# A change to a kernel

A Trainium2 kernel in raw Bass. Each change is traced through the code before it is run; then its result is given, and at the end why.

## The inputs

From the reference program:

~~~python
kernel_name = 'mk_conv_seq_d2_conv_nchw512_r2_0c22c0'
~~~

The reference program's inputs, by name, type and shape:

~~~text
x: float32 [4, 256, 32, 32]
L0_conv_Wb: float32 [256, 256]
L0_conv_Wc: float32 [256, 256]
L0_conv_Wd: float32 [256, 256]
L0_conv_gamma: float32 [1]
L1_conv_gamma: float32 [256]
L1_conv_beta: float32 [256]
L1_conv_wq: float32 [256, 256]
L1_conv_bq: float32 [256]
L1_conv_wk: float32 [256, 256]
L1_conv_bk: float32 [256]
L1_conv_wv: float32 [256, 256]
L1_conv_bv: float32 [256]
L1_conv_wp: float32 [256, 256]
L1_conv_bp: float32 [256]
~~~

## The kernel

This version passes the check below. Parts that the changes do not touch are left out, as marked.

~~~python
from contextlib import ExitStack
import concourse.bass as bass
from concourse import mybir
F32 = mybir.dt.float32
F32R = mybir.dt.float32r
ALU = mybir.AluOpType
ACT = mybir.ActivationFunctionType
AX_X = mybir.AxisListType.X
P = 128
IMAGES = 4
C = 256
KT = C // P
N = 1024
H = 512
NT = N // P
HEADS = 4
HD = C // HEADS
PAIRS = HEADS // 2
GROUP = C // 32
EPS = 1e-5
QSCALE = HD ** -0.5
T0_IMAGE = NT
T1_IMAGE = HEADS * NT
T1_BASE = IMAGES * T0_IMAGE
LAG = 2
FIRST_A = ["a0", "a1", "a2", "a3"]
TAIL0 = ["av0", "t6", "av1", "t7", "y0", "y1", "av2", "next_a0", "av3", "next_a1",
         "y2", "next_a2", "y3", "next_a3"]
TAIL0_LAST = ["av0", "t6", "next_qk0", "av1", "t7", "next_qk1", "y0", "y1", "av2", "next_qk2",
              "av3", "next_qk3", "y2", "next_qk4", "y3", "next_qk5"]
LAYER0 = [n for n in TAIL0 if n not in ("t6", "t7")]
LAYER0_LAST = ["gn0", "gn1"] + [n for n in TAIL0_LAST if n not in ("t6", "t7")]
STEPS1 = {
    0: ["qk6"], 1: ["v0"], 2: ["qk7"], 3: ["v1"], 4: ["v2"], 5: ["v3"],
    6: [("prev_out2", 0, 2)], 7: [("prev_out2", 1, 2)], 8: [("prev_out3", 0, 2)], 9: [("prev_out3", 1, 2)],
    10: ["first_gn0"], 12: ["first_gn1"],
    21: ["next_qk0"], 22: ["out0"], 23: ["next_qk1"], 24: [("out1", 0, 2)],
    25: [("out1", 1, 2), ("next_qk2", 0, 2)], 26: [("next_qk2", 1, 2)], 27: ["next_qk3"],
    29: ["next_qk4"], 30: [("next_qk5", 0, 2)], 31: [("next_qk5", 1, 2)],
}
AV_PARTS = 4
for step in range(T1_IMAGE):
    head_half = (step // AV_PARTS - 1) % 8
    av = ("prev_" if step < AV_PARTS else "") + f"av{head_half}"
    STEPS1.setdefault(step, []).append((av, step % AV_PARTS, AV_PARTS))
STEPS1_ALL = [g for step in range(T1_IMAGE) for g in STEPS1[step]]
LAYER1 = [g if isinstance(g, str) else g[0] for g in STEPS1_ALL if isinstance(g, str) or g[1] == g[2] - 1]
PAIR_ENDS = ["prev_av7", "av1", "av3", "av5"]
EPILOGUE = ["prev_av7", "prev_out2", "prev_out3"]
STEP_EPILOGUE = [("prev_out2", 0, 2), "prev_av7", ("prev_out2", 1, 2), "prev_out3"]
NORM_STEPS0 = [3, 4, 5, 6]
NORM_STEPS1 = [7, 10, 13, 16]
X_HALVES = 2
XT_PARTS = 4
XT_STEPS = [2, 3, 4, 5]
class Plan:
    def __init__(self, names, base, parity, first=False, last=False, ring=True):
        self.names = [n for n in names if not (first and n.startswith("prev_"))
                      and not (last and n.startswith("next_"))
                      and (first or not n.startswith("first_"))]
        self.base, self.parity, self.first, self.last, self.ring = base, parity, first, last, ring
    def has(self, name):
        return name in self.names
    def number(self, name):
        return self.base + self.names.index(name)
    def bank(self, name):
        if not self.ring:
            is_av = [n for n in self.names[self.names.index(name):] if "av" in n]
            if name in is_av or not is_av:
                return int(name[-1]) % 2
            return 1 - int(is_av[0][-1]) % 2
        return (self.parity + self.names.index(name)) % 2
    def before(self, name):
        if self.ring:
            return self.number(name) - 2
        same = [n for n in self.names[:self.names.index(name)] if self.bank(n) == self.bank(name)]
        if same:
            return self.number(same[-1])
        return self.base - (2 if name == "prev_av7" else 1)
    def until(self, name, kinds):
        return sum(n.removeprefix("prev_").removeprefix("next_").removeprefix("first_").startswith(kinds)
                   for n in self.names[:self.names.index(name) + 1])
PLAN_FIRST_A = Plan(FIRST_A, KT, KT)
# ... lines 84 to 90 left out
BASE_EPILOGUE = BASE1_LAST + len(PLAN1_LAST.names)
PLAN_EPILOGUE = Plan(EPILOGUE, BASE_EPILOGUE, BASE_EPILOGUE, ring=False)
def plan0(i, last=False):
    return Plan(LAYER0_LAST if last else LAYER0, BASE0 + len(LAYER0) * i, BASE0)
def plan1(i):
    if isinstance(i, int) and i == 0:
        return PLAN1_FIRST
    if isinstance(i, int) and i == IMAGES - 1:
        return PLAN1_LAST
    return Plan(LAYER1, BASE1_MID + GROUPS1 * (i - 1), BASE1_MID, ring=False)
EXP_CREDIT = 2
TRANS_CREDIT = 4
SPLIT_CREDIT = 2
GROUP_CREDIT = 6
EVAC_CREDIT = 2
FREE_CREDIT = 1
BQ, BK, BV, BP, GNW, GNB, GAMMA = 0, 2, 4, 6, 8, 10, 12
NVEC = 13
GN_SETS = [(0, IMAGES - 1), (IMAGES - 1, IMAGES)]
WEIGHTS = ["b", "c", "d", "q", "k", "v", "p"]
LATER_WEIGHTS = WEIGHTS[2:]
def products(his, los):
    (ah, bh), (al, bl) = his, los
    return [(ah, bh), (al, bh), (ah, bl)]
def build(nc, x, xT, weights, vecs, out):
    y_dram = nc.dram_tensor("y_scratch", (IMAGES, KT, P, N), F32, kind="Internal").ap()
    ctx = ExitStack()
    with ctx:
        def sb(name, shape, dt=F32, scope=ctx):
            return scope.enter_context(nc.sbuf_tensor(name, shape, dt))
        def sem(name):
            return ctx.enter_context(nc.semaphore(name))
# ... lines 123 to 174 left out
        qk = sb("qk", [P, 2, 2, H], F32R)
        v_st = sb("v_st", [P, NT, HEADS, 2, HD], F32R)
        o_sum = sb("o_sum", [P, 2, H])
        o_hi = sb("o_hi", [P, KT, H], F32R)
        o_lo = sb("o_lo", [P, KT, H], F32R)
        y_res = sb("y_res", [P, 2, H])
        scores = ctx.enter_context(nc.psum_tensor("scores", [P, 2, N], F32))
        trans = ctx.enter_context(nc.psum_tensor("trans", [P, 2, H], F32))
        acc = ctx.enter_context(nc.psum_tensor("acc", [P, 2, H], F32))
# ... lines 184 to 221 left out
        o_part = sem("o_part")
        o_high = sem("o_high")
        o_split = sem("o_split")
        yres_loaded = sem("yres_loaded")
        out_stored = sem("out_stored")
        pool_steps = sem("pool_steps")
        CHUNK_DMA = 4 * 16
        QK_IMAGE = 4 * CHUNK_DMA
        def image_groups(step):
            return [g if isinstance(g, str) else g[0] for g in step
                    if isinstance(g, str) or g[1] == g[2] - 1]
        def flat(ap):
            return ap.rearrange("p a b -> p (a b)")
        def pt_block(buf, half_slot, t, h):
            return buf[:, half_slot, 4 * h:4 * h + 4, (t % 4) * P:(t % 4 + 1) * P]
        def xT_part(buf, s):
            n, size = XT_STEPS.index(s), NT // XT_PARTS
            return buf[:, n * size:(n + 1) * size, :].rearrange("p a b -> p (a b)")
        def qk_bias(r):
            return vec[:, BK + r // 4:BK + r // 4 + 1] if r % 4 >= 2 else bq8[:, r // 4:r // 4 + 1]
        block = ctx.enter_context(nc.Block())
        @block.sync
        def _(sp):
# ... lines 245 to 248 left out
            def load_x(i):
                for half in range(X_HALVES):
                    cols = slice(half * H, (half + 1) * H)
                    sp.dma_start(x_raw[:, :, cols], x[i, :, :, cols].rearrange("k p n -> p k n")).then_inc(x_loaded[half], 16)
# ... lines 253 to 256 left out
            def evacuated(plan, name):
                sp.wait_ge(acc_evac, EVAC_CREDIT + plan.number(name) + 1)
            def restack(plan, name):
                r = int(name[-1])
                pair, is_k, half, slot = r // 4, r % 4 >= 2, r % 2, r % 2
                cols = slice(half * H, (half + 1) * H)
                evacuated(plan, name)
                for n in range(2):
                    head, rows = 2 * pair + n, slice(n * HD, (n + 1) * HD)
                    for u in range(2):
                        if is_k:
                            dst, src = k_st[u * HD:(u + 1) * HD, :, head, cols], qk[rows, slot, :, :]
                        else:
                            dst, src = q_st[u * HD:(u + 1) * HD, head, cols], qk[rows, slot, u, :]
                        sp.dma_start(dst.bitcast(F32), src.bitcast(F32)).then_inc(qk_stacked[slot], 16)
            def load_y(i):
                sp.dma_start(y_in[:, :, :, :], y_dram[i].rearrange("k p (a n) -> p k a n", a=2)).then_inc(y_loaded, 16)
# ... lines 274 to 296 left out
            def load_residual(i, half):
                sp.wait_ge(out_stored, FREE_CREDIT + 64 * i + 32 * half)
                for o in range(2):
                    sp.dma_start(y_res[:, o, :], y_dram[i, o, :, half * H:(half + 1) * H]).then_inc(yres_loaded, 16)
            def store(plan, name, i):
                n = int(name[-1])
                evacuated(plan, name)
                sp.dma_start(out[i, n % 2, :, (n // 2) * H:(n // 2 + 1) * H], y_res[:, n % 2, :]).then_inc(out_stored, 16)
            def image1(i):
                plan = plan1(i)
                restack(plan, "qk6")
                if plan.first:
                    sp.wait_ge(y_stored, FREE_CREDIT + IMAGES * 64)
                restack(plan, "qk7")
                if not plan.last:
                    sp.wait_ge(h_split, 4 * i + 4)
                    load_y(i + 1)
                if not plan.first:
                    store(plan, "prev_out2", i - 1)
                    store(plan, "prev_out3", i - 1)
                load_residual(i, 0)
                for name in plan.names:
                    if name.startswith("next_qk"):
                        restack(plan, name)
                    elif name.startswith("out"):
                        store(plan, name, i)
                load_residual(i, 1)
# ... lines 324 to 331 left out
        def _(pool):
            pool.sem_inc(o_split, FREE_CREDIT)
            nc.gpsimd.memset(ident[:, :], 0.0).then_inc(consts_ready, 1)
            nc.gpsimd.memset(gavg[:, :], 1.0 / GROUP).then_inc(consts_ready, 1)
            pool.wait_ge(consts_ready, 2)
            nc.gpsimd.affine_select(out=ident[:, :], in_=ident[:, :], compare_op=ALU.not_equal, fill=1.0,
                                    base=0, pattern=[[-1, P]], channel_multiplier=1).then_inc(consts_ready, 1)
            groups = gavg[:, :].rearrange("p (g c) -> p g c", c=GROUP)
            nc.gpsimd.affine_select(out=groups, in_=groups, compare_op=ALU.is_ge, fill=0.0, base=0,
                                    pattern=[[-GROUP, P // GROUP], [0, GROUP]], channel_multiplier=1).then_inc(consts_ready, 1)
            nc.gpsimd.memset(minus_half[:, :, :], -0.5).then_inc(consts_ready, 1)
            pool.wait_ge(consts_ready, 5)
            nc.gpsimd.affine_select(out=groups, in_=groups, compare_op=ALU.is_ge, fill=0.0, base=GROUP - 1,
                                    pattern=[[GROUP, P // GROUP], [0, GROUP]], channel_multiplier=-1).then_inc(consts_ready, 1)
            def wait_scalar(semaphore, value):
                pool.wait_ge(semaphore, value)
                pool.sem_inc(pool_steps, 1)
            def normalise(t0, t):
                wait_scalar(rsum_ready, t0 + t + 1)
                p = prob[:, t % 2, :]
                nc.gpsimd.tensor_scalar(p, p, rsum[:, t % 2:t % 2 + 1], 1.0, ALU.mult, ALU.mult)\
                    .then_inc(prob_ready, 1)
            def norm_chunk(n, c):
                k, half = c // 2, c % 2
                if c == 0:
                    wait_scalar(y_loaded, 16 * n + 16)
                    wait_scalar(gn_affine, n + 1)
                y = y_in[:, k, half, :]
                nc.gpsimd.tensor_scalar(y, y, gn_now[:, k:k + 1], gn_now[:, KT + k:KT + k + 1],
                                        ALU.mult, ALU.add).then_inc(h_full, 1)
            def norm_chunk_low(n, c):
                k, half = c // 2, c % 2
                pool.wait_ge(h_high, 4 * n + c + 1)
                dst = slice(half * H, (half + 1) * H)
                nc.gpsimd.tensor_tensor(h_lo[:, k, dst], y_in[:, k, half, :], h_hi[:, k, dst].bitcast(F32),
                                        ALU.subtract).then_inc(h_split, 1)
            def norm_root(n):
                images = slice(*GN_SETS[n])
                pool.wait_ge(gn_var_ready, n + 1)
                nc.gpsimd.tensor_tensor(gn_root[:, images, :], gn_var[:, images, :], minus_half[:, images, :],
                                        ALU.pow).then_inc(gn_root_ready, 1)
            def norm_step(n, steps, s, behind):
                if s - behind in steps:
                    norm_chunk_low(n, steps.index(s - behind))
                if s in steps:
                    norm_chunk(n, steps.index(s))
            with pool.Fori(0, IMAGES - 1) as i:
                for t in range(T0_IMAGE):
                    normalise(T0_IMAGE * i, t)
            for t in range(T0_IMAGE):
                if t == 2:
                    norm_root(0)
                normalise(T0_IMAGE * (IMAGES - 1), t)
                norm_step(0, NORM_STEPS0, t, 1)
            normalise(T1_BASE, 0)
            def pair_low(i, j):
                pool.wait_ge(o_high, 4 * i + j // 2 + 1)
                pair = (j // 2) % 2
                nc.gpsimd.tensor_tensor(o_lo[:, pair, :], o_sum[:, pair, :],
                                        o_hi[:, pair, :].bitcast(F32), ALU.subtract).then_inc(o_split, 1)
            def pairs_of(i, step):
                for name in image_groups(step):
                    if name in PAIR_ENDS:
                        pair_low(i - 1 if name == "prev_av7" else i, int(name[-1]))
            def image1(i):
                plan = plan1(i)
                for s in range(T1_IMAGE):
                    if s + 1 < T1_IMAGE or not plan.last:
                        normalise(T1_BASE + T1_IMAGE * i, s + 1)
                    if plan.first and s == 13:
                        norm_root(1)
                    if not plan.last:
                        norm_step(i + 1, NORM_STEPS1, s, 2)
                    if s > 0:
                        pairs_of(i, [g for g in STEPS1[s - 1] if plan.has(g if isinstance(g, str) else g[0])])
            image1(0)
            with pool.Fori(1, IMAGES - 1) as i:
                image1(i)
            image1(IMAGES - 1)
            pairs_of(IMAGES, STEP_EPILOGUE)
        @block.scalar
        def _(act):
            act.sem_inc(exp_ready, EXP_CREDIT)
            def wait_acc(number):
                act.wait_ge(acc_done, GROUP_CREDIT + number + 1)
            def exp(t0, t):
                act.wait_ge(max_ready, t0 + t + 1)
                act.wait_ge(transposed, TRANS_CREDIT + 2 * (t0 + t) - 2)
                nc.scalar.activation(prob[:, t % 2, :], scores[:, t % 2, :], ACT.Exp,
                                     bias=negmax[:, t % 2:t % 2 + 1], scale=1.0,
                                     accum_out=rowsum[:, t % 2:t % 2 + 1]).then_inc(exp_ready, 1)
            def trans_high(t0, t, av_before):
                if t % 4 == 0 and av_before is not None:
                    wait_acc(av_before)
                for h in range(2):
                    act.wait_ge(transposed, TRANS_CREDIT + 2 * (t0 + t) + h + 1)
                    nc.scalar.activation(pt_block(pt_hi, (t // 4) % 2, t, h),
                                         trans[:, h, :].rearrange("p (j n) -> p j n", n=P),
                                         ACT.Copy).then_inc(pt_high, 1)
            def weight_high(w):
                nc.scalar.activation(flat(w_hi[w]), flat(w_raw[w]), ACT.Copy,
                                     scale=QSCALE if w == "q" else 1.0).then_inc(w_high, 1)
            def x_part_high(i, half):
                act.wait_ge(x_loaded[half], 16 * i + 16)
                cols = slice(half * H, (half + 1) * H)
                nc.scalar.activation(x_hi[:, :, cols], x_raw[:, :, cols], ACT.Copy).then_inc(x_high, 1)
            def high(dst, plan, name):
                wait_acc(plan.number(name))
                nc.scalar.activation(dst, acc[:, plan.bank(name), :], ACT.Copy).then_inc(acc_high, 1)
            def a_high(plan, name):
                a = int(name[-1])
                high(a_hi[:, a % 2, (a // 2) * H:(a // 2 + 1) * H], plan, name)
# ... lines 444 to 456 left out
            def chunk_high(plan, name, i):
                r = int(name[-1])
                act.wait_ge(qk_stacked[r % 2], FREE_CREDIT + QK_IMAGE * i + CHUNK_DMA * (r // 2))
                wait_acc(plan.number(name))
                nc.scalar.activation(qk[:, r % 2, 0, :], acc[:, plan.bank(name), :], ACT.Identity,
                                     bias=qk_bias(r), scale=1.0).then_inc(acc_high, 1)
            def norm_chunk_high(n, c):
                k, half = c // 2, c % 2
                act.wait_ge(h_full, 4 * n + c + 1)
                nc.scalar.activation(h_hi[:, k, half * H:(half + 1) * H], y_in[:, k, half, :], ACT.Copy)\
                    .then_inc(h_high, 1)
            def image0(i, last):
                plan, t0 = plan0(i, last), T0_IMAGE * i
                def trans(t):
                    before = BASE0 + len(LAYER0) * (i - 1) + LAYER0.index("av3" if t >= 4 else "av1")
                    trans_high(t0, t, before)
# ... lines 473 to 498 left out
            def values_high(plan, name):
                v = int(name[-1])
                wait_acc(plan.number(name))
                for j in range(2):
                    ins = nc.scalar.activation(
                        v_st[:, 2 * v + j, :, 0, :],
                        acc[:, plan.bank(name), j * C:(j + 1) * C].rearrange("p (h d) -> p h d", d=HD), ACT.Copy)
                ins.then_inc(acc_high, 1)
            def output_rows(plan, name, i):
                j = int(name[-1])
                pair = (j // 2) % 2
                rows = slice((j % 2) * HD, (j % 2 + 1) * HD)
                wait_acc(plan.number(name))
                if j % 2 == 0:
                    act.wait_ge(o_split, FREE_CREDIT + 4 * i + max(j // 2 - 1, 0))
                nc.scalar.activation(o_sum[rows, pair, :], acc[HD:2 * HD, plan.bank(name), :], ACT.Identity,
                                     bias=vec[rows, BV + pair:BV + pair + 1], scale=1.0).then_inc(o_part, 1)
            def pair_high(plan, name, i):
                pair = (int(name[-1]) // 2) % 2
                act.wait_ge(acc_evac, EVAC_CREDIT + plan.number(name) + 1)
                nc.scalar.activation(o_hi[:, pair, :], o_sum[:, pair, :], ACT.Copy).then_inc(o_high, 1)
            def pairs_of(plan, step, i):
                for name in image_groups(step):
                    if plan.has(name) and name in PAIR_ENDS:
                        pair_high(plan, name, i - 1 if name == "prev_av7" else i)
            def evacuate(plan, step, i):
                for name in image_groups(step):
                    if not plan.has(name):
                        continue
                    if name.startswith("next_qk"):
                        chunk_high(plan, name, i + 1)
                    elif name.startswith("qk"):
                        chunk_high(plan, name, i)
                    elif name.startswith("v"):
                        values_high(plan, name)
                    elif name == "prev_av7":
                        output_rows(plan, name, i - 1)
                    elif name.startswith("av"):
                        output_rows(plan, name, i)
            for t in range(LAG):
                exp(T1_BASE, t)
            def image1(i):
                plan, t1 = plan1(i), T1_BASE + T1_IMAGE * i
                for s in range(T1_IMAGE):
                    j = s // 4
                    if j >= 2:
                        before = plan.number(f"av{j - 2}")
                    elif plan.first:
                        before = None
                    elif j == 1:
                        before = plan.number("prev_av7")
                    else:
                        before = plan.base - (LAYER1[::-1].index("av6") + 1)
                    trans_high(t1, s, before)
                    if s + LAG < T1_IMAGE or not plan.last:
                        exp(t1, s + LAG)
                    if not plan.last and s - 1 in NORM_STEPS1:
                        norm_chunk_high(i + 1, NORM_STEPS1.index(s - 1))
                    if s > 0:
                        pairs_of(plan, STEPS1[s - 1], i)
                    evacuate(plan, STEPS1[s], i)
            image1(0)
            with act.Fori(1, IMAGES - 1) as i:
                image1(i)
            image1(IMAGES - 1)
            evacuate(PLAN_EPILOGUE, STEP_EPILOGUE, IMAGES)
            pairs_of(PLAN_EPILOGUE, STEP_EPILOGUE, IMAGES)
        @block.vector
        def _(dve):
            dve.sem_inc(acc_evac, EVAC_CREDIT)
            dve.sem_inc(xT_split, FREE_CREDIT)
            dve.sem_inc(pt_split, SPLIT_CREDIT)
            def row_max(t0, t):
                dve.wait_ge(scores_ready, t0 + t + 1)
                nc.vector.tensor_reduce(negmax[:, t % 2:t % 2 + 1], scores[:, t % 2, :], AX_X, ALU.max,
                                        negate=True).then_inc(max_ready, 1)
            def recip(t0, t):
                dve.wait_ge(exp_ready, EXP_CREDIT + t0 + t + 1)
                nc.vector.reciprocal(rsum[:, t % 2:t % 2 + 1], rowsum[:, t % 2:t % 2 + 1]).then_inc(rsum_ready, 1)
            def trans_low(t0, t):
                for h in range(2):
                    dve.wait_ge(pt_high, 2 * (t0 + t) + h + 1)
                    slot = (t // 4) % 2
                    nc.vector.tensor_tensor(pt_block(pt_lo, slot, t, h),
                                            trans[:, h, :].rearrange("p (j n) -> p j n", n=P),
                                            pt_block(pt_hi, slot, t, h).bitcast(F32),
                                            ALU.subtract).then_inc(pt_split, 1)
            def wait_acc(number):
                dve.wait_ge(acc_done, GROUP_CREDIT + number + 1)
            links = [0]
            def link(instructions):
                for ins in instructions:
                    ins.then_inc(gn_chain, 1)
                links[0] += len(instructions)
                dve.wait_ge(gn_chain, links[0])
            def norm_channels(n):
                first, end = GN_SETS[n]
                for m in range(KT * first, KT * end):
                    nc.vector.bn_aggr(gn_mv[:, m // KT, m % KT, :], y_stats[:, m * 12:(m + 1) * 12])\
                        .then_inc(gn_stats, 1)
            def norm_deviations(n, plan, name="gn0"):
                images = slice(*GN_SETS[n])
                size = GN_SETS[n][1] - GN_SETS[n][0]
                avg = acc[:, plan.bank(name), 0:size * KT * 2].rearrange("p (i k v) -> p i k v", k=KT, v=2)
                wait_acc(plan.number(name))
                nc.vector.tensor_copy(gn_mean[:, images, :], avg[:, :, :, 0]).then_inc(gn_chain, 1)
                links[0] += 1
                nc.vector.tensor_copy(gn_var[:, images, :], avg[:, :, :, 1]).then_inc(acc_evac, 1)
                dve.wait_ge(gn_chain, links[0])
                link([nc.vector.tensor_tensor(gn_dev[:, images, :], gn_mv[:, images, :, 0], gn_mean[:, images, :],
                                              ALU.subtract)])
                nc.vector.tensor_tensor(gn_sqdev[:, images, :], gn_dev[:, images, :], gn_dev[:, images, :],
                                        ALU.mult).then_inc(gn_dev_ready, 1)
            def norm_variance(n, plan, name="gn1"):
                images = slice(*GN_SETS[n])
                size = GN_SETS[n][1] - GN_SETS[n][0]
                dev = acc[:, plan.bank(name), 0:size * KT].rearrange("p (i k) -> p i k", k=KT)
                wait_acc(plan.number(name))
                dve.wait_ge(acc_evac, EVAC_CREDIT + plan.number(name.replace("1", "0")) + 1)
                nc.vector.scalar_tensor_tensor(gn_var[:, images, :], dev, EPS, gn_var[:, images, :],
                                               ALU.add, ALU.add).then_inc(acc_evac, 1)
                dve.wait_ge(acc_evac, EVAC_CREDIT + plan.number(name) + 1)
                dve.sem_inc(gn_var_ready, 1)
            def norm_affine(n):
                first, end = GN_SETS[n]
                dve.wait_ge(gn_root_ready, n + 1)
                images = range(first, end)
                link([nc.vector.tensor_tensor(gn_scale[:, m, 0:KT], gn_root[:, m, :], vec[:, GNW:GNW + KT],
                                              ALU.mult) for m in images])
                link([nc.vector.tensor_tensor(gn_scale[:, m, KT:2 * KT], gn_mean[:, m, :],
                                              gn_scale[:, m, 0:KT], ALU.mult) for m in images])
                link([nc.vector.tensor_tensor(gn_scale[:, m, KT:2 * KT], vec[:, GNB:GNB + KT],
                                              gn_scale[:, m, KT:2 * KT], ALU.subtract) for m in images])
            def norm_next(m):
                nc.vector.tensor_copy(gn_now[:, :], gn_scale[:, m, :]).then_inc(gn_affine, 1)
            def weight_low(w):
                dve.wait_ge(w_high, WEIGHTS.index(w) + 1)
                nc.vector.scalar_tensor_tensor(flat(w_lo[w]), flat(w_raw[w]), QSCALE if w == "q" else 1.0,
                                               flat(w_hi[w]).bitcast(F32), ALU.mult, ALU.subtract).then_inc(w_split, 1)
            def x_part_low(i, half):
                dve.wait_ge(x_high, X_HALVES * i + half + 1)
                cols = slice(half * H, (half + 1) * H)
                nc.vector.tensor_tensor(x_lo[:, :, cols], x_raw[:, :, cols], x_hi[:, :, cols].bitcast(F32),
                                        ALU.subtract).then_inc(x_split, 1)
            def low(lo, hi, plan, name, highs):
                dve.wait_ge(acc_high, highs)
                nc.vector.tensor_tensor(lo, acc[:, plan.bank(name), :], hi.bitcast(F32),
                                        ALU.subtract).then_inc(acc_evac, 1)
            def a_low(plan, name, highs):
                a = int(name[-1])
                cols = slice((a // 2) * H, (a // 2 + 1) * H)
                low(a_lo[:, a % 2, cols], a_hi[:, a % 2, cols], plan, name, highs)
# ... lines 651 to 653 left out
            for ct in range(KT):
                dve.wait_ge(acc_high, ct + 1)
                nc.vector.tensor_tensor(wk_lo[:, ct, :], acc[:, ct, 0:C], wk_hi[:, ct, :].bitcast(F32),
                                        ALU.subtract).then_inc(acc_evac, 1)
            x_part_low(0, 1)
            for n, (name, w) in enumerate(zip(FIRST_A, LATER_WEIGHTS)):
# ... lines 660 to 662 left out
            dve.wait_ge(vec_loaded, 16)
            nc.vector.tensor_scalar(bq8[:, :], vec[:, BQ:BQ + 2], QSCALE, None, ALU.mult).then_inc(w_split, 1)
            HIGH0 = KT + len(FIRST_A)
            KINDS0, KINDS1 = ("a", "qk"), ("v", "qk")
            HIGH_IMAGE0 = plan0(0).until(LAYER0[-1], KINDS0)
            HIGH_LAYER0 = HIGH0 + HIGH_IMAGE0 * (IMAGES - 1) + plan0(IMAGES - 1, True).until(LAYER0_LAST[-1], KINDS0)
            HIGH_IMAGE1 = plan1(1).until(plan1(1).names[-1], KINDS1)
            def chunk_low(plan, name, highs):
                r = int(name[-1])
                dve.wait_ge(acc_high, highs)
                nc.vector.scalar_tensor_tensor(qk[:, r % 2, 1, :], acc[:, plan.bank(name), :], qk_bias(r),
                                               qk[:, r % 2, 0, :].bitcast(F32),
                                               ALU.add, ALU.subtract).then_inc(acc_evac, 1)
            def image0(i, last):
                plan, t0 = plan0(i, last), T0_IMAGE * i
                highs = HIGH0 + HIGH_IMAGE0 * i
                def result(a):
                    if a == 0:
                        dve.wait_ge(res_loaded, 64 * i + 64)
                    wait_acc(plan.number(f"y{a}"))
                    nc.vector.scalar_tensor_tensor(y_out[:, a, :], acc[:, plan.bank(f"y{a}"), :],
                                                   vec[:, GAMMA:GAMMA + 1], y_out[:, a, :],
                                                   ALU.mult, ALU.add).then_inc(acc_evac, 1)
                    dve.wait_ge(acc_evac, EVAC_CREDIT + plan.number(f"y{a}") + 1)
                    col = ((i * KT + a % 2) * 2 + a // 2) * 6
                    nc.vector.bn_stats(y_stats[:, bass.ds(col, 6)], y_out[:, a, :]).then_inc(y_ready, 1)
                if last:
                    dve.wait_ge(y_ready, 4 * (IMAGES - 1))
                    norm_channels(0)
                for s in range(T0_IMAGE):
# ... lines 693 to 697 left out
                    if s in XT_STEPS:
                        dve.wait_ge(xT_high, XT_PARTS * i + XT_STEPS.index(s) + 1)
                        nc.vector.tensor_tensor(xT_part(xT_lo, s), xT_part(xT_raw, s),
                                                xT_part(xT_hi, s).bitcast(F32), ALU.subtract).then_inc(xT_split, 1)
                    if last and s == 0:
                        norm_deviations(0, plan)
# ... lines 704 to 728 left out
            norm_channels(1)
            def values_low(plan, name, highs):
                v = int(name[-1])
                dve.wait_ge(acc_high, highs)
                for j in range(2):
                    ins = nc.vector.tensor_tensor(
                        v_st[:, 2 * v + j, :, 1, :],
                        acc[:, plan.bank(name), j * C:(j + 1) * C].rearrange("p (h d) -> p h d", d=HD),
                        v_st[:, 2 * v + j, :, 0, :].bitcast(F32), ALU.subtract)
                ins.then_inc(acc_evac, 1)
            def output_add(plan, name, i):
                j = int(name[-1])
                pair = (j // 2) % 2
                rows = slice((j % 2) * HD, (j % 2 + 1) * HD)
                dve.wait_ge(o_part, 8 * i + j + 1)
                nc.vector.tensor_tensor(o_sum[rows, pair, :], acc[0:HD, plan.bank(name), :],
                                        o_sum[rows, pair, :], ALU.add).then_inc(acc_evac, 1)
            def result(plan, name, i):
                n = int(name[-1])
                o = n % 2
                wait_acc(plan.number(name))
                dve.wait_ge(yres_loaded, 64 * i + 32 * (n // 2) + 32)
                nc.vector.scalar_tensor_tensor(y_res[:, o, :], acc[:, plan.bank(name), :],
                                               vec[:, BP + o:BP + o + 1], y_res[:, o, :],
                                               ALU.add, ALU.add).then_inc(acc_evac, 1)
            def evacuate(plan, step, i, highs_before):
                for name in image_groups(step):
                    if not plan.has(name):
                        continue
                    highs = highs_before + plan.until(name, KINDS1)
                    if name == "first_gn0":
                        norm_deviations(1, plan, name)
                    elif name == "first_gn1":
                        norm_variance(1, plan, name)
                    elif name.startswith(("next_qk", "qk")):
                        chunk_low(plan, name, highs)
                    elif name.startswith("v"):
                        values_low(plan, name, highs)
                    elif name == "prev_av7":
                        output_add(plan, name, i - 1)
                    elif name.startswith("av"):
                        output_add(plan, name, i)
                    elif name.startswith("prev_out"):
                        result(plan, name, i - 1)
                    else:
                        result(plan, name, i)
            row_max(T1_BASE, 0)
            recip(T1_BASE, 0)
            row_max(T1_BASE, 1)
            def image1(i):
                plan, t1 = plan1(i), T1_BASE + T1_IMAGE * i
                highs = HIGH_LAYER0 + HIGH_IMAGE1 * i
                for s in range(T1_IMAGE):
                    if s + 1 < T1_IMAGE or not plan.last:
                        recip(t1, s + 1)
                    if s + LAG < T1_IMAGE or not plan.last:
                        row_max(t1, s + LAG)
                    trans_low(t1, s)
                    if s == 1 and not plan.last:
                        dve.wait_ge(h_split, 4 * i + 4)
                        norm_next(i + 1)
                    if s == 15 and plan.first:
                        norm_affine(1)
                    evacuate(plan, STEPS1[s], i, highs)
            image1(0)
            with dve.Fori(1, IMAGES - 1) as i:
                image1(i)
            image1(IMAGES - 1)
            evacuate(PLAN_EPILOGUE, STEP_EPILOGUE, IMAGES, 0)
        @block.tensor
        def _(pe):
            pe.sem_inc(transposed, TRANS_CREDIT)
            pe.sem_inc(acc_done, GROUP_CREDIT)
            def run(dst, pairs, starts=True, stops=True):
                for n, (w, m) in enumerate(pairs):
                    ins = nc.tensor.matmul(dst, w, m, start=(starts and n == 0),
                                           stop=(stops and n == len(pairs) - 1))
                return ins
            def bank_free(plan, name):
                pe.wait_ge(acc_evac, EVAC_CREDIT + plan.before(name) + 1)
            def group(plan, name, pairs, cols=slice(0, H), part=0, parts=1):
                if part == 0:
                    bank_free(plan, name)
                size = len(pairs) // parts
                ins = run(acc[:, plan.bank(name), cols], pairs[part * size:(part + 1) * size],
                          part == 0, part == parts - 1)
                if part == parts - 1:
                    ins.then_inc(acc_done, 1)
            def evacuated(number):
                pe.wait_ge(acc_evac, EVAC_CREDIT + number + 1)
            def over_k(w, m):
                return [pair for k in range(KT)
                        for pair in products((w(0, k), m(0, k)), (w(1, k), m(1, k)))]
            def transpose_tile(t0, t):
                pe.wait_ge(prob_ready, t0 + t + 1)
                for h in range(2):
                    pe.wait_ge(pt_split, 2 * (t0 + t) + h + 1)
                    for b in range(4):
                        j = 4 * h + b
                        ins = nc.tensor.transpose(trans[:, h, b * P:(b + 1) * P],
                                                  prob[:, t % 2, j * P:(j + 1) * P], ident[:, :])
                    ins.then_inc(transposed, 1)
# ... lines 831 to 840 left out
            def a_group(plan, name):
                a = int(name[-1])
                group(plan, name, over_k(lambda part, k: abc(part, k, col(a % 2, P)),
                                         lambda part, k: (x_hi, x_lo)[part][:, k, col(a // 2, H)]))
# ... lines 845 to 849 left out
            def chunk(plan, name, part=0, parts=1):
                r = int(name[-1])
                wt = wk if r % 4 >= 2 else wq
                group(plan, name, over_k(lambda part, k: wt(part, k, col(r // 4, P)),
                                         lambda part, k: h_part(part, k, col(r % 2, H))),
                      part=part, parts=parts)
            def norm_group(plan, name, n, src, width):
                first, end = GN_SETS[n]
                rhs = src[:, first:end].rearrange("p i k v -> p (i k v)" if width == 2 else "p i k -> p (i k)")
                group(plan, name, [(gavg[:, :], rhs)], slice(0, (end - first) * KT * width))
            def image0(i, last):
                plan, t0 = plan0(i, last), T0_IMAGE * i
                def scores0(s):
                    pe.wait_ge(exp_ready, t0 + s + 1)
                    for mh in range(2):
                        ins = run(scores[:, s % 2, col(mh, H)],
                                  over_k(lambda part, k: (a_hi, a_lo)[part][:, k, col(s, P)],
                                         lambda part, k: (x_hi, x_lo)[part][:, k, col(mh, H)]))
                    ins.then_inc(scores_ready, 1)
                def values(n):
                    half, ct = n // 2, n % 2
                    if ct == 0:
                        pe.wait_ge(pt_split, SPLIT_CREDIT + 2 * t0 + 8 * (half + 1))
                    group(plan, f"av{n}", [
                        pair for j in range(NT)
                        for pair in products((xT_hi[:, j, col(ct, P)], pt_hi[:, half, j, :]),
                                             (xT_lo[:, j, col(ct, P)], pt_lo[:, half, j, :]))])
                def result(n):
                    if n % 2 == 0:
                        evacuated(plan.number(f"av{n + 1}"))
                    if n == 0:
                        pe.wait_ge(w_split, len(WEIGHTS) + 1)
                    group(plan, f"y{n}", over_k(
                        lambda part, k: wd(part, k, col(n % 2, P)),
                        lambda part, k: (u_hi, u_lo)[part][:, k, :]))
# ... lines 885 to 918 left out
            def project_v(plan, name):
                v = int(name[-1])
                bank_free(plan, name)
                for j in range(2):
                    ins = run(acc[:, plan.bank(name), col(j, C)],
                              over_k(lambda part, k: h_part(part, k, col(2 * v + j, P)),
                                     lambda part, k: wv(part, k, slice(0, C))))
                ins.then_inc(acc_done, 1)
            def values(plan, name, part, parts, t1):
                j = int(name[-1])
                if part == 0:
                    pe.wait_ge(pt_split, SPLIT_CREDIT + 2 * t1 + 8 * (j + 1))
                if name == "av0":
                    evacuated(plan.number(f"v{part}"))
                group(plan, name, [(v_st[:, b, j % 4, :, :].rearrange("p v d -> p (v d)"), src[:, j % 2, b, :])
                                   for b in range(NT) for src in (pt_hi, pt_lo)], part=part, parts=parts)
            def project_out(plan, name, i, part, parts):
                n = int(name[-1])
                if n % 2 == 0:
                    pe.wait_ge(o_split, FREE_CREDIT + 4 * i + n + (1 if part + 1 < parts else 2))
                group(plan, name, over_k(lambda part, k: wp(part, k, col(n % 2, P)),
                                         lambda part, k: (o_hi, o_lo)[part][:, k, :]), part=part, parts=parts)
            def run_groups(plan, step, i, t1):
                for g in step:
                    name, part, parts = g if not isinstance(g, str) else (g, 0, 1)
                    if not plan.has(name):
                        continue
                    if name == "next_qk0":
                        pe.wait_ge(h_split, 4 * i + 8)
                    if name == "first_gn0":
                        pe.wait_ge(gn_stats, KT * IMAGES)
                        norm_group(plan, name, 1, gn_mv, 2)
                    elif name == "first_gn1":
                        pe.wait_ge(gn_dev_ready, 2)
                        norm_group(plan, name, 1, gn_sqdev, 1)
                    elif name.startswith(("next_qk", "qk")):
                        chunk(plan, name, part, parts)
                    elif name == "prev_av7":
                        values(plan, name, part, parts, t1 - T1_IMAGE)
                    elif name.startswith("av"):
                        values(plan, name, part, parts, t1)
                    elif name.startswith("v"):
                        project_v(plan, name)
                    elif name.startswith("prev_out"):
                        project_out(plan, name, i - 1, part, parts)
                    else:
                        project_out(plan, name, i, part, parts)
            def scores1(i, t1, s):
                head, tile = (s // 4) % 4, 4 * (s // 16) + s % 4
                if s in (0, 8):
                    for slot in range(2):
                        pe.wait_ge(qk_stacked[slot], FREE_CREDIT + QK_IMAGE * i + CHUNK_DMA * (2 if s == 0 else 4))
                pe.wait_ge(exp_ready, t1 + s + 1)
                for mh in range(2):
                    ins = run(scores[:, s % 2, col(mh, H)],
                              [(q_st[:, head, col(tile, P)], k_st[:, part, head, col(mh, H)]) for part in range(2)])
                ins.then_inc(scores_ready, 1)
            for t in range(LAG):
                scores1(0, T1_BASE, t)
            def image1(i):
                plan, t1 = plan1(i), T1_BASE + T1_IMAGE * i
                for s in range(T1_IMAGE):
                    if plan.first and s == 0:
                        run_groups(plan, STEPS1[s], i, t1)
                    if s + LAG < T1_IMAGE:
                        scores1(i, t1, s + LAG)
                    elif not plan.last:
                        scores1(i + 1, t1 + T1_IMAGE, s + LAG - T1_IMAGE)
                    transpose_tile(t1, s)
                    if not (plan.first and s == 0):
                        run_groups(plan, STEPS1[s], i, t1)
# ... lines 990 to 994 left out
_IN = {"x": "x", "b": "L0_conv_Wb", "c": "L0_conv_Wc", "d": "L0_conv_Wd", "q": "L1_conv_wq",
       "k": "L1_conv_wk", "v": "L1_conv_wv", "p": "L1_conv_wp"}
def kernel(**inputs):
# ... lines 998 to 1014 left out
    t = {n: nc.dram_tensor(n, a.shape, F32, kind="ExternalInput").ap() for n, a in arrays.items()}
    out = nc.dram_tensor("out_0", (IMAGES, KT, P, N), F32, kind="ExternalOutput").ap()
# ... lines 1017 to 1020 left out
~~~

## The check

Each version is built for the chip and then run in the instruction-level simulator with its race detector on. The run must end, and the outputs must be finite and agree with the reference within bounds. A version can fail by a data race, a semaphore race, a deadlock, NaN or inf, wrong values, a read of memory that it has not written, or a refusal by the build. The simulator fills memory that was never written with NaN and refuses most reads of bytes that still belong to an earlier tile.

## Change 1, to the kernel above

~~~diff
--- before.py
+++ after.py
@@ -31,12 +31,11 @@
 LAYER0 = [n for n in TAIL0 if n not in ("t6", "t7")]
 LAYER0_LAST = ["gn0", "gn1"] + [n for n in TAIL0_LAST if n not in ("t6", "t7")]
 STEPS1 = {
-    0: ["qk6"], 1: ["v0"], 2: ["qk7"], 3: ["v1"], 4: ["v2"], 5: ["v3"],
-    6: [("prev_out2", 0, 2)], 7: [("prev_out2", 1, 2)], 8: [("prev_out3", 0, 2)], 9: [("prev_out3", 1, 2)],
-    10: ["first_gn0"], 12: ["first_gn1"],
-    21: ["next_qk0"], 22: ["out0"], 23: ["next_qk1"], 24: [("out1", 0, 2)],
-    25: [("out1", 1, 2), ("next_qk2", 0, 2)], 26: [("next_qk2", 1, 2)], 27: ["next_qk3"],
-    29: ["next_qk4"], 30: [("next_qk5", 0, 2)], 31: [("next_qk5", 1, 2)],
+    0: ["first_qk6"], 1: ["qk7"], 2: ["v0"], 3: ["v1"], 5: ["v2"], 6: ["v3"],
+    7: ["prev_out2"], 9: [("prev_out3", 0, 3)], 10: [("prev_out3", 1, 3)],
+    11: [("prev_out3", 2, 3)], 13: ["first_gn0"], 15: ["first_gn1"],
+    21: ["next_qk0"], 22: ["out0"], 23: ["next_qk1"], 25: ["next_qk2"], 26: ["next_qk3"],
+    27: ["out1"], 29: ["next_qk4"], 30: ["next_qk5"], 31: ["next_qk6"],
 }
 AV_PARTS = 4
 for step in range(T1_IMAGE):
@@ -46,10 +45,11 @@
 STEPS1_ALL = [g for step in range(T1_IMAGE) for g in STEPS1[step]]
 LAYER1 = [g if isinstance(g, str) else g[0] for g in STEPS1_ALL if isinstance(g, str) or g[1] == g[2] - 1]
 PAIR_ENDS = ["prev_av7", "av1", "av3", "av5"]
+SUM_BEHIND, PAIR_BEHIND = 1, 2
 EPILOGUE = ["prev_av7", "prev_out2", "prev_out3"]
 STEP_EPILOGUE = [("prev_out2", 0, 2), "prev_av7", ("prev_out2", 1, 2), "prev_out3"]
 NORM_STEPS0 = [3, 4, 5, 6]
-NORM_STEPS1 = [7, 10, 13, 16]
+NORM_STEPS1 = [7, 10, 14, 17]
 X_HALVES = 2
 XT_PARTS = 4
 XT_STEPS = [2, 3, 4, 5]
@@ -230,6 +230,13 @@
         def image_groups(step):
             return [g if isinstance(g, str) else g[0] for g in step
                     if isinstance(g, str) or g[1] == g[2] - 1]
+        def head_outputs(step):
+            return [name for name in image_groups(step) if "av" in name]
+        def other_groups(step):
+            return [name for name in image_groups(step) if "av" not in name]
+        def pair_difference(engine, pair):
+            engine.tensor_tensor(o_lo[:, pair, :], o_sum[:, pair, :], o_hi[:, pair, :].bitcast(F32),
+                                 ALU.subtract).then_inc(o_split, 1)
         def flat(ap):
             return ap.rearrange("p a b -> p (a b)")
         def pt_block(buf, half_slot, t, h):
@@ -304,8 +311,8 @@
                 sp.dma_start(out[i, n % 2, :, (n // 2) * H:(n // 2 + 1) * H], y_res[:, n % 2, :]).then_inc(out_stored, 16)
             def image1(i):
                 plan = plan1(i)
-                restack(plan, "qk6")
                 if plan.first:
+                    restack(plan, "first_qk6")
                     sp.wait_ge(y_stored, FREE_CREDIT + IMAGES * 64)
                 restack(plan, "qk7")
                 if not plan.last:
@@ -386,11 +393,9 @@
             normalise(T1_BASE, 0)
             def pair_low(i, j):
                 pool.wait_ge(o_high, 4 * i + j // 2 + 1)
-                pair = (j // 2) % 2
-                nc.gpsimd.tensor_tensor(o_lo[:, pair, :], o_sum[:, pair, :],
-                                        o_hi[:, pair, :].bitcast(F32), ALU.subtract).then_inc(o_split, 1)
-            def pairs_of(i, step):
-                for name in image_groups(step):
+                pair_difference(nc.gpsimd, (j // 2) % 2)
+            def pairs_of(i, names):
+                for name in names:
                     if name in PAIR_ENDS:
                         pair_low(i - 1 if name == "prev_av7" else i, int(name[-1]))
             def image1(i):
@@ -398,17 +403,16 @@
                 for s in range(T1_IMAGE):
                     if s + 1 < T1_IMAGE or not plan.last:
                         normalise(T1_BASE + T1_IMAGE * i, s + 1)
-                    if plan.first and s == 13:
+                    if plan.first and s == 17:
                         norm_root(1)
                     if not plan.last:
                         norm_step(i + 1, NORM_STEPS1, s, 2)
-                    if s > 0:
-                        pairs_of(i, [g for g in STEPS1[s - 1] if plan.has(g if isinstance(g, str) else g[0])])
+                    if s >= PAIR_BEHIND:
+                        pairs_of(i, [name for name in head_outputs(STEPS1[s - PAIR_BEHIND]) if plan.has(name)])
             image1(0)
             with pool.Fori(1, IMAGES - 1) as i:
                 image1(i)
             image1(IMAGES - 1)
-            pairs_of(IMAGES, STEP_EPILOGUE)
         @block.scalar
         def _(act):
             act.sem_inc(exp_ready, EXP_CREDIT)
@@ -521,13 +525,13 @@
                 for name in image_groups(step):
                     if plan.has(name) and name in PAIR_ENDS:
                         pair_high(plan, name, i - 1 if name == "prev_av7" else i)
-            def evacuate(plan, step, i):
-                for name in image_groups(step):
+            def evacuate(plan, names, i):
+                for name in names:
                     if not plan.has(name):
                         continue
                     if name.startswith("next_qk"):
                         chunk_high(plan, name, i + 1)
-                    elif name.startswith("qk"):
+                    elif name.startswith(("qk", "first_qk")):
                         chunk_high(plan, name, i)
                     elif name.startswith("v"):
                         values_high(plan, name)
@@ -549,19 +553,22 @@
                         before = plan.number("prev_av7")
                     else:
                         before = plan.base - (LAYER1[::-1].index("av6") + 1)
+                    if s >= SUM_BEHIND:
+                        evacuate(plan, head_outputs(STEPS1[s - SUM_BEHIND]), i)
                     trans_high(t1, s, before)
                     if s + LAG < T1_IMAGE or not plan.last:
                         exp(t1, s + LAG)
                     if not plan.last and s - 1 in NORM_STEPS1:
                         norm_chunk_high(i + 1, NORM_STEPS1.index(s - 1))
-                    if s > 0:
-                        pairs_of(plan, STEPS1[s - 1], i)
-                    evacuate(plan, STEPS1[s], i)
+                    if s >= PAIR_BEHIND:
+                        pairs_of(plan, STEPS1[s - PAIR_BEHIND], i)
+                    evacuate(plan, other_groups(STEPS1[s]), i)
+                evacuate(plan, head_outputs(STEPS1[T1_IMAGE - 1]), i)
             image1(0)
             with act.Fori(1, IMAGES - 1) as i:
                 image1(i)
             image1(IMAGES - 1)
-            evacuate(PLAN_EPILOGUE, STEP_EPILOGUE, IMAGES)
+            evacuate(PLAN_EPILOGUE, image_groups(STEP_EPILOGUE), IMAGES)
             pairs_of(PLAN_EPILOGUE, STEP_EPILOGUE, IMAGES)
         @block.vector
         def _(dve):
@@ -751,8 +758,8 @@
                 nc.vector.scalar_tensor_tensor(y_res[:, o, :], acc[:, plan.bank(name), :],
                                                vec[:, BP + o:BP + o + 1], y_res[:, o, :],
                                                ALU.add, ALU.add).then_inc(acc_evac, 1)
-            def evacuate(plan, step, i, highs_before):
-                for name in image_groups(step):
+            def evacuate(plan, names, i, highs_before):
+                for name in names:
                     if not plan.has(name):
                         continue
                     highs = highs_before + plan.until(name, KINDS1)
@@ -760,7 +767,7 @@
                         norm_deviations(1, plan, name)
                     elif name == "first_gn1":
                         norm_variance(1, plan, name)
-                    elif name.startswith(("next_qk", "qk")):
+                    elif "qk" in name:
                         chunk_low(plan, name, highs)
                     elif name.startswith("v"):
                         values_low(plan, name, highs)
@@ -777,24 +784,30 @@
             row_max(T1_BASE, 1)
             def image1(i):
                 plan, t1 = plan1(i), T1_BASE + T1_IMAGE * i
-                highs = HIGH_LAYER0 + HIGH_IMAGE1 * i
+                highs = HIGH_LAYER0 + (0 if plan.first else 1 + HIGH_IMAGE1 * i)
                 for s in range(T1_IMAGE):
                     if s + 1 < T1_IMAGE or not plan.last:
                         recip(t1, s + 1)
                     if s + LAG < T1_IMAGE or not plan.last:
                         row_max(t1, s + LAG)
                     trans_low(t1, s)
+                    if s >= SUM_BEHIND:
+                        evacuate(plan, head_outputs(STEPS1[s - SUM_BEHIND]), i, highs)
                     if s == 1 and not plan.last:
                         dve.wait_ge(h_split, 4 * i + 4)
                         norm_next(i + 1)
-                    if s == 15 and plan.first:
+                    if s == 18 and plan.first:
                         norm_affine(1)
-                    evacuate(plan, STEPS1[s], i, highs)
+                    evacuate(plan, other_groups(STEPS1[s]), i, highs)
+                evacuate(plan, head_outputs(STEPS1[T1_IMAGE - 1]), i, highs)
             image1(0)
             with dve.Fori(1, IMAGES - 1) as i:
                 image1(i)
             image1(IMAGES - 1)
-            evacuate(PLAN_EPILOGUE, STEP_EPILOGUE, IMAGES, 0)
+            output_add(PLAN_EPILOGUE, "prev_av7", IMAGES - 1)
+            dve.wait_ge(o_high, 4 * IMAGES)
+            pair_difference(nc.vector, 1)
+            evacuate(PLAN_EPILOGUE, ["prev_out2", "prev_out3"], IMAGES, 0)
         @block.tensor
         def _(pe):
             pe.sem_inc(transposed, TRANS_CREDIT)
@@ -951,7 +964,7 @@
                     elif name == "first_gn1":
                         pe.wait_ge(gn_dev_ready, 2)
                         norm_group(plan, name, 1, gn_sqdev, 1)
-                    elif name.startswith(("next_qk", "qk")):
+                    elif "qk" in name:
                         chunk(plan, name, part, parts)
                     elif name == "prev_av7":
                         values(plan, name, part, parts, t1 - T1_IMAGE)
~~~

### Trace

1. The diff, in order.
 - `STEPS1`: `qk6` becomes `first_qk6` (first image only) and `next_qk6` (step 31). The v, out and gn groups move, `prev_out2` is whole and `prev_out3` has three parts. Touches `acc` banks and numbers.
 - `SUM_BEHIND`, `PAIR_BEHIND`, `NORM_STEPS1`: head sums run one step late, pair splits two; h writes move.
 - Helpers `head_outputs`, `other_groups`, `pair_difference` (`o_lo`, `o_split`).
 - sync: restack of `first_qk6` only when first.
 - gpsimd: `norm_root(1)` at 17, pairs two behind, epilogue pair removed.
 - scalar: late head sums, `first_qk`.
 - vector: same lateness, new `highs`, `norm_affine(1)` at 18, `pair_difference` in the epilogue.
 - tensor: `"qk" in name`.

2. Names and banks. The av pieces are appended after each step's entries. The middle list is qk7, v0, v1, prev_av7, v2, v3, prev_out2, av0, prev_out3, av1, av2, av3, next_qk0, out0, next_qk1, av4, next_qk2, next_qk3, out1, av5, next_qk4, next_qk5, next_qk6, av6. Banks from `bank`: qk7, v0, v1 are 0; prev_av7, v2, v3, prev_out2 are 1; av0 and prev_out3 are 0; av1 is 1; next_qk0, out0, next_qk1 are 1; next_qk2, next_qk3, out1 are 0; next_qk4 to 6 are 1. A group run between an av's parts never takes that av's bank.

3. Is each bank free when reused? `before` gives prev_av7 `base - 2` = next_qk6, bank 1, and qk7 `base - 1` = av6, bank 0; both fit the new tail. av0 waits for v1, v2 for prev_av7, prev_out3 for av0, av1 for prev_out2, next_qk2 for av4, av6 for out1. In the first image first_qk6 to v3 lie in bank 1 and av0 falls back to `base - 1`. No group opens over an unread one.

4. Does the vector engine raise `acc_evac` in number order although heads are late? Step 3: v1. Step 4: prev_av7. Step 5: v2. Step 7: prev_out2; step 8: av0. Step 11: prev_out3; step 12: av1. Step 15: first_gn1; step 16: av2. Step 27: out1; step 28: av5. Step 31: next_qk6, then av6 by the line after the loop. The order equals the list, so every `number(...) + 1` wait keeps its meaning.

5. `acc_high` counts. The first image has first_qk6, qk7, v0 to v3 and seven next_qk: 13. The middle has 12 (`HIGH_IMAGE1`). `0 if plan.first else 1 + HIGH_IMAGE1 * i` gives 13 at i=1 and 25 at i=2. `until` strips `first_`. The counts agree.

6. Does av0 read `v_st` too early? Parts 0 to 3 run at steps 4 to 7 and wait `evacuated(plan.number(f"v{part}"))`; v2 is issued at 5 and v3 at 6, each a step before its part. Each part covers two blocks b, as each v does. Covered.

7. Can next_qk6's restack overwrite `k_st` heads 2 and 3, half 0, still read by this image's scores? Those are read at s=24 to 31. `scores1(i, t1, s + LAG)` issues tile 31 at PE step 29, while next_qk6 runs at step 31 and its restack waits for its `acc_evac`. The Trainium skill's TensorE page states that MATMULs complete in program order, so the reads are over. next_qk5 (q heads 2 and 3, half 1) at step 30 follows tile 31 as well; next_qk1 at step 23 follows tile 23, issued at 21.

8. `qk_stacked`. next_qk6 takes slot 0 and waits for `QK_IMAGE*(i+1) + 3*64`, so r4 has landed before `qk` is rewritten. The s=0 score wait asks for two chunks per slot; r4's DMAs cannot supply r2's counts, because r4's `chunk_high` already waited for r2. The s=8 wait asks for four: next_qk6 and qk7. For i=0, first_qk6 fills that place. The sync loop restacks every `next_qk`, including the sixth, in evacuation order.

9. h buffers. The first h_hi write for image i+1 is scalar s=8; v3, the last reader, was awaited by `values_high` at s=6. h_lo follows `h_high`. The last low part is at Pool s=19; next_qk0 at PE step 21 waits `h_split >= 4i+8`. next_qk6 is still before image i+1's own overwrites.

10. Group norm of image 3. gn0 at 13 raises `gn_dev_ready`; gn1 at 15 waits for it; Pool s=17 waits `gn_var_ready`; vector s=18 waits `gn_root_ready`. Pool s=17 first normalises tile 18, whose reciprocal the vector engine issues at s=17. No cycle. norm_next(3) comes in image 2.

11. o buffers. prev_av7 is summed at step 4; `pair_high` and `pair_low` are at 5; prev_out2 at 7 waits `1 + 4(i-1) + 2 + 2`, all four pairs. av0's `output_rows` at scalar 8 waits `1 + 4i`; av4 at 24 waits for av1's pair (Pool 13); out0 at PE 22 waits for av3's (Pool 21). `o_hi` pair 0 is overwritten at 29 after `acc_evac` covers av5, numbered after out1; at 13 after av1, numbered after prev_out3. prev_out3's six products divide into three parts of two.

12. pt slots. Scalar s=8 waits for av0, finished at PE 7; s=4 for prev_av7, finished at PE 3; s=0 for `base - 1`, and av6 is still last in `LAYER1`.

13. Cycle check on one step: scalar s begins with the head of PE step s-1, whose run needs tiles and evacuations through s-1 only; vector s takes `trans_low(s)` before that head, and scalar gives `output_rows` before `trans_high(s)`. Nothing waits ahead.

14. With the epilogue, two engines raise `o_split`. Could vector's increment satisfy PE's wait for 16 in place of Pool's av5 pair? Vector's `output_add` needs `o_part` 32, from scalar waiting on prev_av7's `acc_done`. Provided the unprinted call runs `STEP_EPILOGUE` as it stands, prev_out2 part 0 precedes prev_av7 and waits `>= 16` first. Only Pool can have made 16, so the 17th is ordered after it. Part 0 uses k=0 only, so pair 1 is not needed early.

15. Operands of the vector `pair_difference`: all SBUF, all start at partition 0, dtypes as the Pool form. The Trainium skill warns that same-engine order does not make a read after write safe. Here `o_high >= 16` stands behind scalar's wait on `acc_evac`, which the `output_add` raises. `o_lo` pair 1's last reader, out1, was evacuated by this engine. Pool loses its call together with its wait.

16. Lines 84 to 90 (bases) and 990 to 994 are left out; the printed uses derive from lists. No fault was found. The riskiest new access is the vector write of `o_lo` pair 1, closed by `dve.wait_ge(o_high, 4 * IMAGES)` and PE's earlier wait for 16. The forecast is a pass.

Verdict before the run: it passes the check (chance of passing: 88 in 100).

### Result

The version passed the check.

## Why change 1 passed

A near version deadlocked:

~~~text
DeadlockException: Deadlock detected!
simulate(): machine quiescent with 12 timeline(s) still parked — deadlock:
  Core 0: PE waits for DVE, DVE waits for PE.
  The program has branches, so an instruction said to be still to come may never run.
  Core 0: PE is stuck at I-6363 (Matmult, kernel.py:817): acc_evac (Sem127) is 90 and must be >= 91. DVE I-3430 (TensorScalarPtr, kernel.py:680) adds 1 on each pass of its loop, and DVE is stuck in that loop at I-3562; 43 more instructions would add to it.
[cut]
~~~

From that version to this one:

~~~diff
--- before.py
+++ after.py
@@ -33,6 +33,6 @@
 STEPS1 = {
     0: ["first_qk6"], 1: ["qk7"], 2: ["v0"], 3: ["v1"], 5: ["v2"], 6: ["v3"],
-    7: [("prev_out2", 0, 2)], 9: [("prev_out2", 1, 2)], 10: [("prev_out3", 0, 2)],
-    11: [("prev_out3", 1, 2)], 13: ["first_gn0"], 15: ["first_gn1"],
+    7: ["prev_out2"], 9: [("prev_out3", 0, 3)], 10: [("prev_out3", 1, 3)],
+    11: [("prev_out3", 2, 3)], 13: ["first_gn0"], 15: ["first_gn1"],
     21: ["next_qk0"], 22: ["out0"], 23: ["next_qk1"], 25: ["next_qk2"], 26: ["next_qk3"],
     27: ["out1"], 29: ["next_qk4"], 30: ["next_qk5"], 31: ["next_qk6"],
~~~

The easiest place to break is `prev_out2`, which runs while `av0` is still open: `av0` has its four parts at steps 4 to 7. A group's number and bank follow from the step in which it ends. In this version `7: ["prev_out2"]` ends just before `av0`'s last part, so the list reads v3, prev_out2, av0. `bank` then gives `1 - 0` = 1 against `av0`'s 0, and `before` names v3.

The near version put the second half at step 9. `av0` then came first in the list, and the next av after `prev_out2` was av1, so `prev_out2` got bank 0. Its `before` became `av0`. Part 0 at step 7 waited in `bank_free` for `av0`'s evacuation, while `av0`'s last part stood behind it on the same queue.

The message fits. Adding up the printed lists gives a first base of 58, 24 groups in the first image, and `av0` as number 88 in the first middle pass. `EVAC_CREDIT + 88 + 1` is 91, the value PE waits for at 90. Which DVE wait is parked is not named; `row_max` for tile 10 is likely, since its scores come at PE step 8. The rule comes from the code. The original's halves at 6 and 7 kept the safe order.

On a chip. No chip run of this version is shown, and a pass in the simulator leaves that open.

The trace in hindsight. The forecast was right. Step 2 decided it: its list puts prev_out2 before av0, gives it bank 1, and states that "a group run between an av's parts never takes that av's bank". That is exactly what the near version broke. Step 3 lists several `before` results but not prev_out2's own, which is v3. Step 14 rested on the unprinted epilogue call on PE, and step 16 on unprinted bases; the pass leaves no race or deadlock there in the simulator. Step 16 ranked the vector write of `o_lo` as riskiest, while the near run shows the `STEPS1` order was a tighter spot.

To carry over. When groups move between steps and their banks and numbers are derived from the order in which they end, recompute `bank` and `before` for each group that starts inside another's parts. Check that its wait does not name a group whose last part is issued later on the same engine.
